# A change to a kernel

A Trainium2 kernel in raw Bass. Each change is traced through the code before it is run; then its result is given, and at the end why.

## The inputs

From the reference program:

~~~python
kernel_name = 'mk_xattn_ffn_d4_seqx_r8_1363f0'
~~~

The reference program's inputs, by name, type and shape:

~~~text
x: float32 [16, 128, 256]
ctx_2048: float32 [16, 128, 256]
mask_1xSxS2_ff0: float32 [1, 128, 128]
mask_BxS2_ff1: float32 [16, 128]
L0_xattn_Wq: float32 [256, 2048]
L0_xattn_bq: float32 [2048]
L0_xattn_Wk: float32 [256, 512]
L0_xattn_bk: float32 [512]
L0_xattn_Wv: float32 [256, 512]
L0_xattn_bv: float32 [512]
L0_xattn_Wo: float32 [2048, 256]
L0_xattn_qn_w: float32 [128]
L0_xattn_kn_w: float32 [128]
L0_ffn_w_gate: float32 [256, 1024]
L0_ffn_w_up: float32 [256, 1024]
L0_ffn_w_down: float32 [1024, 256]
L1_xattn_Wq: float32 [256, 256]
L1_xattn_bq: float32 [256]
L1_xattn_Wk: float32 [256, 256]
L1_xattn_bk: float32 [256]
L1_xattn_Wv: float32 [256, 256]
L1_xattn_bv: float32 [256]
L1_xattn_Wqf: float32 [64, 16]
L1_xattn_Wkf: float32 [64, 16]
L1_xattn_Wo: float32 [256, 256]
L1_xattn_bo: float32 [256]
L1_ffn_wg_router: float32 [32, 256]
L1_ffn_w_gate: float32 [32, 256, 176]
L1_ffn_w_up: float32 [32, 256, 176]
L1_ffn_w_down: float32 [32, 176, 256]
L1_ffn_ws_gate: float32 [256, 352]
L1_ffn_ws_up: float32 [256, 352]
L1_ffn_ws_down: float32 [352, 256]
L2_xattn_wq: float32 [256, 256]
L2_xattn_bq: float32 [256]
L2_xattn_wkv: float32 [512, 256]
L2_xattn_bkv: float32 [512]
L2_xattn_wp: float32 [256, 256]
L2_xattn_bp: float32 [256]
L2_ffn_w_gating: float32 [2, 256, 1024]
L2_ffn_w_linear: float32 [1024, 256]
L3_xattn_Wq: float32 [512, 256]
L3_xattn_Wk: float32 [256, 64]
L3_xattn_Wv: float32 [256, 64]
L3_xattn_Wsk: float32 [256, 64]
L3_xattn_Wsv: float32 [256, 64]
L3_xattn_Wo: float32 [256, 256]
L3_ffn_gate_w: float32 [1024, 256]
L3_ffn_gate_b: float32 [1024]
L3_ffn_val_w: float32 [1024, 256]
L3_ffn_val_b: float32 [1024]
L3_ffn_out_w: float32 [256, 1024]
L3_ffn_out_b: float32 [256]
~~~

## The kernel

This version passes the check below. Parts that the changes do not touch are left out, as marked.

~~~python
import concourse.bass as bass
from concourse import mybir
from contextlib import ExitStack
F32 = mybir.dt.float32
BF16 = mybir.dt.bfloat16
FP8 = mybir.dt.float8e4
I32 = mybir.dt.int32
U32 = mybir.dt.uint32
ALU = mybir.AluOpType
ACT = mybir.ActivationFunctionType
AX = mybir.AxisListType
B, S, H = 16, 128, 256
P = 128
T = B * S
HC = H // P
# ... lines 16 to 36 left out
        self.sem = ctx.enter_context(nc.semaphore(name))
        self.per, self.credit = per, credit
        if isinstance(ctx, Stage):
            ctx.sems.append(self.sem)
    def at(self, t, k=0):
        value = t * self.per + (self.credit + k + 1)
        assert not isinstance(value, int) or value > 0
        return value
def tile_cols(t, width, count=1):
    return bass.ds(t * width, width * count)
def layernorm(nc, mem, name, keep=False, loads=None):
    ctx = Stage(nc)
    with ctx:
        def sb(what, shape, dt=F32):
            return ctx.enter_context(nc.sbuf_tensor(f"{name}_{what}", shape, dt))
        mean, diff, var, rstd, shift = (sb(w, [P, B]) for w in ("mean", "diff", "var", "rstd", "shift"))
        xn = sb("xn", [P, 4, H])
        turned = [ctx.enter_context(nc.psum_tensor(f"{name}_turned{j}", [P, H], F32)) for j in range(4)]
# ... lines 55 to 109 left out
    NH, NKV, D = 16, 4, 128
# ... lines 111 to 114 left out
        def sb(what, shape, dt=F32):
            return ctx.enter_context(nc.sbuf_tensor(f"ga_{what}", shape, dt))
        def bank(what):
            return ctx.enter_context(nc.psum_tensor(f"ga_{what}", [P, 512], F32))
        def signal(what, per=1, credit=0):
            return Signal(ctx, nc, f"ga_{what}", 2 * per, credit)
        w = mem.ga
        xt, ct = sb("xt", [P, 2, HC, P]), sb("ct", [P, 2, HC, P])
        v = sb("v", [P, 2, NKV * D])
        k_tok, k_rms = sb("k_tok", [P, NKV * D]), sb("k_rms", [P, NKV * D])
        kt = sb("kt", [P, 2, NKV, P])
        q_tok = sb("q_tok", [P, 2, G * D])
        qt = sb("qt", [P, 2, G * P])
# ... lines 128 to 130 left out
        score = sb("score", [P, 2, G * P])
# ... lines 132 to 137 left out
        turned, turned_p, mixed, summed = bank("turned"), bank("turned_p"), bank("mixed"), bank("summed")
        scored = [bank(f"scored{j}") for j in range(2)]
# ... lines 140 to 156 left out
        exped = signal("exped", NKV, 2)
# ... lines 158 to 161 left out
        mixed_s = signal("mixed", NKV, 8)
        out_moved = signal("out_moved", NKV, 1)
        summed_s = signal("summed", NKV, 4)
        added = signal("added", 1, 1)
        stat = signal("stat", 1)
        ready = signal("ready")
        LAST = 2 * NKV - 1
        def number(n, last=False):
# ... lines 170 to 225 left out
                def project(t, m, lhs, weight):
                    pe.wait_ge(tok.sem, tok.at(t, m - 2))
                    for c in range(HC):
                        last = pe.matmul(proj[m % 2][:, :], lhs[:, c, :], weight[:, c, :], start=(c == 0), stop=(c == HC - 1))
                    last.then_inc(projected.sem, 1)
# ... lines 231 to 370 left out
                def add(t, b):
                    row = mem.x_tile(t * 2 + b)
                    dve.wait_ge(summed_s.sem, summed_s.at(t, NKV * b + NKV - 1))
                    dve.tensor_tensor(row, row, summed[:, 0:H], ALU.add).then_inc(added.sem, 1)
                    dve.wait_ge(added.sem, added.at(t, b))
                    dve.bn_stats(mem.stats_tile(t * 2 + b), row).then_inc(stat.sem, 1)
# ... lines 377 to 464 left out
    I = 1024
# ... lines 466 to 469 left out
        def sb(what, shape, dt=F32):
            return ctx.enter_context(nc.sbuf_tensor(f"sf_{what}", shape, dt))
        def bank(what):
            return ctx.enter_context(nc.psum_tensor(f"sf_{what}", [P, 512], F32))
        def signal(what, per=1, credit=0):
            return Signal(ctx, nc, f"sf_{what}", per, credit)
# ... lines 476 to 488 left out
        turned = [bank(f"turned{j}") for j in range(2)]
        down = bank("down")
# ... lines 491 to 498 left out
        turn = signal("turn", 2, 2)
        moved = signal("moved", 2, 2)
        downed = signal("downed", 1, 1)
        added = signal("added", 1, 1)
# ... lines 503 to 621 left out
    NH, D, F = 16, 16, 64
    TG = 4
    GT = TG * P
    D1 = D + 1
# ... lines 626 to 628 left out
        def sb(what, shape, dt=F32):
            return ctx.enter_context(nc.sbuf_tensor(f"la_{what}", shape, dt))
        def bank(what):
            return ctx.enter_context(nc.psum_tensor(f"la_{what}", [P, 512], F32))
        def signal(what, per=1, credit=0):
            return Signal(ctx, nc, f"la_{what}", per, credit)
        w = mem.la
        ct = sb("ct", [P, HC, GT])
        qt, kt = sb("qt", [P, HC, GT]), sb("kt", [P, HC, GT])
# ... lines 638 to 641 left out
        own = sb("own", [P, FC, 2, D1])
# ... lines 643 to 648 left out
        value, pair, mix, turned = bank("value"), bank("pair"), bank("mix"), bank("turned")
        NP = 2 * HC + FC
        ready = signal("ready", 4)
# ... lines 652 to 656 left out
        valued = signal("valued", TG, 1)
        v_moved = signal("v_moved", TG, 1)
        paired = signal("paired", TG, 1)
        kv_moved = signal("kv_moved", TG, 1)
        mixed_s = signal("mixed", TG, 1)
        z_step = signal("z_step", 2 * TG)
        normed = signal("normed", TG, 1)
        turn = signal("turn", TG, 1)
        t_moved = signal("t_moved", TG, 1)
        summed = signal("summed", TG, 1)
        biased = signal("biased", TG)
        added = signal("added", TG, 1)
# ... lines 669 to 689 left out
                    def project(n, pairs):
                        pe.wait_ge(moved.sem, moved.at(t, n - 2))
                        for c, (lhs, rhs) in enumerate(pairs):
                            last = pe.matmul(proj[n % 2][:, :], lhs, rhs, start=(c == 0), stop=(c == len(pairs) - 1))
                        last.then_inc(projected.sem, 1)
# ... lines 695 to 835 left out
        def sb(what, shape, dt=F32):
            return ctx.enter_context(nc.sbuf_tensor(f"mr_{what}", shape, dt))
        def bank(what):
            return ctx.enter_context(nc.psum_tensor(f"mr_{what}", [P, 512], F32))
# ... lines 840 to 845 left out
        row = sb("row", [P, 1])
        chosen = sb("chosen", [P, TOPK, B, NE], BF16)
        picks, before = sb("picks", [P, B, NE], BF16), sb("before", [P, B, NE], BF16)
        tri, ones = sb("tri", [P, P], BF16), sb("ones", [P, P], BF16)
        count, tiles, ends, first = (sb(x, [P, NE]) for x in ("count", "tiles", "ends", "first"))
# ... lines 851 to 860 left out
        exped = Signal(ctx, nc, "mr_exped")
        step = Signal(ctx, nc, "mr_step")
        ready = Signal(ctx, nc, "mr_ready")
# ... lines 864 to 968 left out
def moe_dispatch(nc, mem, A):
    RINGS = STAGED
    ctx = Stage(nc)
    with ctx:
        def sb(what, shape, dt=F32):
            return ctx.enter_context(nc.sbuf_tensor(f"md_{what}", shape, dt))
        def bank(what):
            return ctx.enter_context(nc.psum_tensor(f"md_{what}", [P, 512], F32))
        def signal(what, per=1, credit=0):
            return Signal(ctx, nc, f"md_{what}", per, credit)
# ... lines 979 to 990 left out
        turned, down = bank("turned"), bank("down")
        scattered = mem.scattered
        ready = signal("ready")
# ... lines 994 to 998 left out
        turn = signal("turn")
        moved = signal("moved")
        downed = signal("downed")
        added = signal("added")
# ... lines 1003 to 1021 left out
        with nc.Block() as block:
# ... lines 1023 to 1116 left out
            def _(dve):
# ... lines 1118 to 1127 left out
                def add(t):
                    dve.wait_ge(downed.sem, downed.at(t))
                    row = mem.x[:, t, :]
                    dve.tensor_tensor(row, row, down[:, 0:H], ALU.add).then_inc(added.sem, 1)
# ... lines 1132 to 1153 left out
def moe_experts(nc, mem):
    KC = 2
    ctx = Stage(nc)
    with ctx:
        def sb(what, shape, dt=F32):
            return ctx.enter_context(nc.sbuf_tensor(f"me_{what}", shape, dt))
        def bank(what):
            return ctx.enter_context(nc.psum_tensor(f"me_{what}", [P, 512], F32))
        def signal(what, per=1, credit=0):
            return Signal(ctx, nc, f"me_{what}", per, credit)
# ... lines 1164 to 1171 left out
        both = [bank(f"both{j}") for j in range(2)]
        turned_x = [bank(f"turned_x{j}") for j in range(2)]
        down = [bank(f"down{j}") for j in range(2)]
# ... lines 1175 to 1188 left out
        downed = signal("downed", 1, RING)
        y_moved = signal("y_moved", 1, 2)
        LAST = SLOT_TILES - 1
        with nc.Block() as block:
# ... lines 1193 to 1219 left out
            def _(pe):
# ... lines 1221 to 1244 left out
                def go_down(i, j, place):
# ... lines 1246 to 1353 left out
def moe_combine(nc, mem):
    GROUPS = 4
    ctx = Stage(nc)
    with ctx:
        rows = ctx.enter_context(nc.sbuf_tensor("mc_rows", [P, SUMS, B, H], F32))
        read = [Signal(ctx, nc, f"mc_read{g}") for g in range(GROUPS)]
        added = Signal(ctx, nc, "mc_added", per=SUMS)
        stat = Signal(ctx, nc, "mc_stat")
        GT = B // GROUPS
        with nc.Block() as block:
# ... lines 1364 to 1369 left out
            def _(dve):
                for t in range(B):
                    row = mem.x[:, t, :]
# ... lines 1373 to 1378 left out
def quantized_layernorm(nc, mem, name, values, loads=None):
    dt = F32 if values else BF16
    ctx = Stage(nc)
    with ctx:
        def sb(what, shape, dt=F32):
            return ctx.enter_context(nc.sbuf_tensor(f"{name}_{what}", shape, dt))
        mean, diff, var, rstd, shift, top, scale = (sb(w, [P, B]) for w in ("mean", "diff", "var", "rstd", "shift", "top", "scale"))
        xn, shifted, rounded = sb("xn", [P, B, H]), sb("shifted", [P, 4, H]), sb("rounded", [P, 4, H], dt)
        turned = [ctx.enter_context(nc.psum_tensor(f"{name}_turned{j}", [P, H], dt)) for j in range(4)]
# ... lines 1388 to 1391 left out
        topped = Signal(ctx, nc, f"{name}_topped", per=4)
# ... lines 1393 to 1398 left out
        with nc.Block() as block:
# ... lines 1400 to 1408 left out
            def _(dve):
# ... lines 1410 to 1420 left out
                with dve.Fori(0, B // 4) as t:
# ... lines 1422 to 1425 left out
                    for j in range(4):
                        dve.wait_ge(normed.sem, normed.at(t, j))
                        dve.tensor_reduce(top[:, bass.ds(t * 4 + j, 1)], mem.tile(xn, t * 4 + j), AX.X, ALU.max,
                                          apply_absolute_value=True).then_inc(topped.sem, 1)
                dve.wait_ge(topped.sem, B)
                if values:
# ... lines 1432 to 1437 left out
                with dve.Fori(0, B // 4) as t:
# ... lines 1439 to 1442 left out
                    for j in range(4):
# ... lines 1444 to 1446 left out
                        if values:
                            dve.tensor_scalar(rounded[:, j, :], shifted[:, j, :], ROUND, mem.x_step[:, one],
                                              ALU.subtract, ALU.mult).then_inc(xn_ready.sem, 1)
                        else:
                            dve.tensor_scalar(rounded[:, j, :], shifted[:, j, :], ROUND, None, ALU.subtract).then_inc(xn_ready.sem, 1)
                    dve.wait_ge(xn_ready.sem, xn_ready.at(t, 3))
            @block.tensor
            def _(pe):
                pe.sem_inc(turn_done.sem, 4)
                ident = mem.ident if values else mem.ident16
                with pe.Fori(0, B // 4) as t:
                    for j in range(4):
                        pe.wait_ge(xn_ready.sem, xn_ready.at(t, j))
                        pe.wait_ge(moved.sem, moved.at(t, j - 4))
                        for c in range(HC):
                            last = pe.transpose(turned[j][:, c * P:(c + 1) * P], rounded[:, j, c * P:(c + 1) * P], ident[:, :])
                        last.then_inc(turn_done.sem, 1)
            @block.scalar
            def _(act):
                act.sem_inc(moved.sem, 4)
                with act.Fori(0, B // 4) as t:
                    for j in range(4):
                        act.wait_ge(turn_done.sem, turn_done.at(t, j))
                        act.activation(xnt[:, :, bass.ds((t * 4 + j) * P, P)],
                                       turned[j][:, :].rearrange("p (c s) -> p c s", c=HC), ACT.Copy).then_inc(moved.sem, 1)
class QuantizedWeights:
    def __init__(self, nc, ctx, mem, name, pairs, loaded):
        def sb(what, shape, dt=F32):
            return ctx.enter_context(nc.sbuf_tensor(f"{name}_{what}", shape, dt))
        self.pairs, self.ident, self.loaded = pairs, mem.ident, loaded
        self.top, self.step_of, self.per = (sb(w, [P, len(pairs), HC]) for w in ("top", "step_of", "per"))
        self.shifted, self.rounded = sb("shifted", [P, len(pairs), HC, H]), sb("rounded", [P, len(pairs), HC, H])
        self.turned = ctx.enter_context(nc.psum_tensor(f"{name}_turned", [P, 512], F32))
        self.step = Signal(ctx, nc, f"{name}_step")
        self.turn = Signal(ctx, nc, f"{name}_turn")
        self.moved = Signal(ctx, nc, f"{name}_moved")
    def vector(self, dve, i):
# ... lines 1484 to 1497 left out
        for c in range(HC):
            dve.tensor_scalar(self.rounded[:, i, c, :], self.shifted[:, i, c, :], ROUND, step_of[:, i, c:c + 1], ALU.subtract, ALU.mult).then_inc(step.sem, 1)
    def tensor(self, pe, i):
        pe.wait_ge(self.step.sem, 7 * i + 7)
        if i > 0:
            pe.wait_ge(self.moved.sem, i)
        for c in range(HC):
            for r in range(HC):
                block = c * HC + r
                last = pe.transpose(self.turned[:, block * P:(block + 1) * P], self.rounded[:, i, r, c * P:(c + 1) * P], self.ident[:, :])
        last.then_inc(self.turn.sem, 1)
    def scalar(self, act, i):
        _, target = self.pairs[i]
        act.wait_ge(self.turn.sem, i + 1)
        act.activation(target[:, :, :].rearrange("p c n -> p (c n)"), self.turned[:, :], ACT.Copy).then_inc(self.moved.sem, 1)
def quantized_attention(nc, mem):
    NH, D = 16, 16
# ... lines 1515 to 1521 stand in the diff
            return ctx.enter_context(nc.sbuf_tensor(f"qa_{what}", shape, dt))
        def bank(what):
            return ctx.enter_context(nc.psum_tensor(f"qa_{what}", [P, 512], F32))
# ... lines 1525 to 1543 stand in the diff
        qk_moved = signal("qk_moved", 4, 4)
        spread = signal("spread", HC, 2 * HC)
        valued = signal("valued", 1, 2)
# ... lines 1547 to 1594 stand in the diff
                            for c in range(HC):
# ... lines 1596 to 1612 stand in the diff
                    for h in range(UH):
                        last = pe.transpose(turned[k % 2][:, h * P:(h + 1) * P], probs[:, k % 2, h, :], mem.ident[:, :])
                    last.then_inc(turn.sem, 1)
                def mix_up(t, j, k):
                    if k == 0:
                        pe.wait_ge(v_moved.sem, v_moved.at(t, j))
# ... lines 1619 to 1660 stand in the diff
                t = B // 2 - 1
# ... lines 1662 to 1674 stand in the diff
                    act.wait_ge(spread.sem, spread.at(t, HC * (j - 2) + HC - 1))
                    for n, (target, bias) in enumerate(((qt, w.bq), (kt, w.bk))):
                        for m in range(HC):
                            act.activation(target[:, j % 2, m, :], qk[:, (n * HC + m) * P:(n * HC + m + 1) * P], ACT.Identity,
                                           bias=bias[:, m:m + 1]).then_inc(qk_moved.sem, 1)
                def exp(t, j, k):
                    act.wait_ge(lowered.sem, lowered.at(t, j * U + k))
                    act.wait_ge(turn.sem, turn.at(t, j * U + k - 2))
# ... lines 1683 to 1708 stand in the diff
                    batch(t, 1)
# ... lines 1710 to 1724 stand in the diff
                    dve.wait_ge(topped.sem, topped.at(t, n))
                    dve.wait_ge(exped.sem, exped.at(t, n - 2))
                    dve.tensor_tensor(below[:, k % 2, :, :], scored_unit, top[:, k % 2, :].unsqueeze(2).to_broadcast([P, UH, P]),
                                      ALU.subtract).then_inc(lowered.sem, 1)
# ... lines 1729 to 1742 stand in the diff
                    step(2, dve.tensor_reduce(far[:, :], flat, AX.X, ALU.max, apply_absolute_value=True))
                    step(3, dve.tensor_scalar(size[:, :], far[:, :], 1.0 / 127.0, 1e-8, ALU.mult, ALU.max))
                    step(4, dve.reciprocal(per[:, :], size[:, :]))
                    step(5, dve.tensor_scalar(shifted[:, :], flat, per[:, 0:1], ROUND, ALU.mult, ALU.add))
                    dve.wait_ge(turn_o.sem, turn_o.at(t, j - 1))
# ... lines 1748 to 1781 stand in the diff
    WIDTH = 1024
    def __init__(self, nc, ctx, name, pairs, loaded, loads):
        self.pieces = [(a[:, i:i + self.WIDTH], b[:, i:i + self.WIDTH]) for a, b in pairs for i in range(0, a.shape[1], self.WIDTH)]
        self.loaded, self.loads = loaded, loads
        self.small, self.half = (ctx.enter_context(nc.sbuf_tensor(f"{name}_{w}", [P, 2, self.WIDTH], FP8)) for w in ("small", "half"))
        self.over = ctx.enter_context(nc.sbuf_tensor(f"{name}_over", [P, 2, self.WIDTH], BF16))
        self.halved = Signal(ctx, nc, f"{name}_halved")
        self.step = Signal(ctx, nc, f"{name}_step", per=4)
        self.steps = 4 * len(self.pieces)
    def scalar(self, act, i):
        if i == 0:
            act.wait_ge(self.loaded.sem, 16 * self.loads)
        source, _ = self.pieces[i]
        if i >= 2:
            act.wait_ge(self.step.sem, self.step.at(i - 2, 3))
        act.activation(self.half[:, i % 2, :], source, ACT.Copy, scale=0.5, saturate=False).then_inc(self.halved.sem, 1)
    def vector(self, dve, i):
# ... lines 1799 to 1802 left out
        small, half, over = self.small[:, i % 2, :], self.half[:, i % 2, :], self.over[:, i % 2, :]
# ... lines 1804 to 1807 left out
        dve.tensor_scalar(over, half, -E4M3_TOP / 2, None, ALU.min).then_inc(step.sem, 1)
        dve.wait_ge(step.sem, step.at(i, 1))
        dve.scalar_tensor_tensor(over, half, E4M3_TOP / 2, over, ALU.max, ALU.add).then_inc(step.sem, 1)
        dve.wait_ge(step.sem, step.at(i, 2))
        dve.scalar_tensor_tensor(target, over, 2.0, small, ALU.mult, ALU.add).then_inc(step.sem, 1)
def gelu_ffn(nc, mem):
    F = 1024
    FC = F // P
    UC = 2
    U = FC // UC
    TG = 4
    GT = TG * P
    G = B // TG
# ... lines 1821 to 1824 left out
    with ctx:
        def sb(what, shape, dt=BF16):
            return ctx.enter_context(nc.sbuf_tensor(f"gf_{what}", shape, dt))
        def bank(what, banks=1):
            return ctx.enter_context(nc.psum_tensor(f"gf_{what}", [P, banks, 512], F32))
        def signal(what, per=1):
            return Signal(ctx, nc, f"gf_{what}", per)
# ... lines 1832 to 1834 left out
        g = sb("g", [P, DEEP, UC, GT])
        square, cube, part, inner, root, tanh, more, gate, lin, prod, under = (
            sb(x, [P, 2, UC, GT]) for x in ("square", "cube", "part", "inner", "root", "tanh", "more", "gate", "lin", "prod", "under"))
        half = sb("half", [P, 2, UC, GT], FP8)
        small, over = sb("small", [P, 2, FC, GT], FP8), sb("over", [P, 2, FC, GT])
        y = sb("y", [P, TG, H])
        gates, lins = bank("gates", UC), bank("lins", UC)
# ... lines 1842 to 1855 left out
        downed = signal("downed", TG // 2)
        y_moved = signal("y_moved", TG // 2)
        added = signal("added", TG)
        stat = signal("stat", TG)
        with nc.Block() as block:
            @block.tensor
            def _(pe):
# ... lines 1863 to 1882 left out
                def down(q):
# ... lines 1884 to 1955 left out
            def _(dve):
# ... lines 1957 to 2002 left out
                def finish(q):
                    for k in range(TG):
                        row = mem.x[:, q * TG + k, :]
# ... lines 2006 to 2029 left out
QB = 16
NB = S // QB
NG = WH * QB // P
# ... lines 2033 to 2039 left out
def window_projections(nc, mem):
    TG = 4
    GT = TG * P
    NP = 4
    ctx = Stage(nc)
    with ctx:
        def sb(what, shape, dt=F32):
            return ctx.enter_context(nc.sbuf_tensor(f"wp_{what}", shape, dt))
        def bank(what):
            return ctx.enter_context(nc.psum_tensor(f"wp_{what}", [P, 512], F32))
        def signal(what, per=1, credit=0):
            return Signal(ctx, nc, f"wp_{what}", per, credit)
# ... lines 2052 to 2061 left out
        valued = signal("valued", TG, 2)
        v_moved = signal("v_moved", TG, 2)
# ... lines 2064 to 2130 left out
def window_attention(nc, mem):
    U = NB
    LOWS = 4
    LEAD = 2
    UC = NG * P
    ctx = Stage(nc)
    with ctx:
        def sb(what, shape, dt=F32):
            return ctx.enter_context(nc.sbuf_tensor(f"wa_{what}", shape, dt))
        def bank(what):
            return ctx.enter_context(nc.psum_tensor(f"wa_{what}", [P, 512], F32))
        def signal(what, per=1, credit=0):
            return Signal(ctx, nc, f"wa_{what}", 2 * per, credit)
# ... lines 2144 to 2148 left out
        probs, pt = (sb(x, [P, 2, NG, P]) for x in ("probs", "pt"))
        top = sb("top", [P, LOWS, NG])
        HB = NB // 2
        half = sb("half", [P, 2, HB, NG, WD1])
# ... lines 2153 to 2155 left out
        ot = sb("ot", [P, HC, P])
        score = [bank(f"score{j}") for j in range(2)]
        turned = [bank(f"turned{j}") for j in range(2)]
        mix = [bank(f"mix{j}") for j in range(2)]
        turned_o, down = bank("turned_o"), bank("down")
# ... lines 2161 to 2164 left out
        scored = signal("scored", U, 2 * U)
        biased = signal("biased", U, 2)
        topped = signal("topped", U, 2)
        lowered = [signal(f"lowered{j}", U // 2) for j in range(2)]
        exped = signal("exped", U, LOWS)
        turn = signal("turn", U, 2)
        pt_moved = signal("pt_moved", U, 2)
        mixed_s = signal("mixed", U, 2 * U)
        chain = signal("chain", 8, 8)
        placed = [Signal(ctx, nc, f"wa_placed{h}", 32, 16) for h in range(2)]
        token_read = [Signal(ctx, nc, f"wa_token_read{j}", 16) for j in range(2)]
        turn_o = signal("turn_o", 1, 2)
        o_moved = signal("o_moved", 1, 1)
        downed = signal("downed", 1, 1)
        added = signal("added", 1, 1)
# ... lines 2180 to 2194 left out
                def lower(t, j, k):
                    pool.wait_ge(topped.sem, topped.at(t, j * U + k))
                    lower_unit(pool, k).then_inc(lowered[1].sem, 1)
# ... lines 2198 to 2232 left out
                def turn_probs(t, j, k):
                    pe.wait_ge(exped.sem, exped.at(t, j * U + k))
                    pe.wait_ge(pt_moved.sem, pt_moved.at(t, j * U + k - 2))
                    for g in range(NG):
                        last = pe.transpose(turned[k % 2][:, g * P:(g + 1) * P], probs[:, k % 2, g, :], mem.ident[:, :])
                    last.then_inc(turn.sem, 1)
# ... lines 2239 to 2249 left out
                def turn_mixed(t, j):
                    pe.wait_ge(token_read[j % 2].sem, (t + j // 2) * 16 + 16)
                    pe.wait_ge(o_moved.sem, o_moved.at(t, j - 1))
                    for c in range(HC):
                        last = pe.transpose(turned_o[:, c * P:(c + 1) * P], by_token[:, j % 2, c * P:(c + 1) * P], mem.ident[:, :])
                    last.then_inc(turn_o.sem, 1)
                def go_down(t, j):
                    pe.wait_ge(o_moved.sem, o_moved.at(t, j))
                    pe.wait_ge(added.sem, added.at(t, j - 1))
                    for c in range(HC):
                        last = pe.matmul(down[:, 0:H], ot[:, c, :], w.wo[:, c, :], start=(c == 0), stop=(c == HC - 1))
                    last.then_inc(downed.sem, 1)
# ... lines 2262 to 2298 left out
                def exp(t, j, k):
                    act.wait_ge(lowered[k % 2].sem, lowered[k % 2].at(t, (j * U + k) // 2))
                    act.wait_ge(turn.sem, turn.at(t, j * U + k - 2))
                    act.activation(probs[:, k % 2, :, :], low[:, k % LOWS, :, :], ACT.Exp).then_inc(exped.sem, 1)
                def move_probs(t, j, k):
                    act.wait_ge(turn.sem, turn.at(t, j * U + k))
                    act.wait_ge(mixed_s.sem, mixed_s.at(t, j * U + k - 2))
                    act.activation(pt[:, k % 2, :, :].rearrange("p h n -> p (h n)"), turned[k % 2][:, :], ACT.Copy).then_inc(pt_moved.sem, 1)
                def move_mixed(t, j):
                    act.wait_ge(turn_o.sem, turn_o.at(t, j))
                    act.wait_ge(downed.sem, downed.at(t, j - 1))
                    act.activation(ot[:, :, :].rearrange("p c (i q) -> p c i q", q=QB),
                                   turned_o[:, 0:H].rearrange("p (c q i) -> p c i q", c=HC, q=QB), ACT.Copy).then_inc(o_moved.sem, 1)
# ... lines 2312 to 2424 left out
        def sb(what, shape, dt=F32):
            return ctx.enter_context(nc.sbuf_tensor(f"{name}_{what}", shape, dt))
        M = len(matrices)
        self.matrices, self.loaded = matrices, loaded
        self.sums, self.ones = sb("sums", [P, M]), sb("ones", [P, P])
        self.up, self.down = sb("up", [P, M]), sb("down", [P, M])
# ... lines 2431 to 2468 left out
        def sb(what, shape, dt=F32):
            return ctx.enter_context(nc.sbuf_tensor(f"tf_{what}", shape, dt))
        def bank(what, dt=F32):
            return ctx.enter_context(nc.psum_tensor(f"tf_{what}", [P, 2048 // (2 if dt == BF16 else 4)], dt))
        def signal(what, per=1, credit=0):
            return Signal(ctx, nc, f"tf_{what}", per, credit)
# ... lines 2475 to 2479 left out
        rounded = sb("rounded", [P, F], BF16)
# ... lines 2481 to 2484 left out
        turned, down = bank("turned", BF16), bank("down")
        scaled = signal("scaled")
        staged = signal("staged")
        biased = signal("biased")
# ... lines 2489 to 2494 left out
        chain = signal("chain", 6, 12)
        turn = signal("turn", 1, 1)
        moved = signal("moved", 1, 1)
        downed = signal("downed", 1, 1)
        added = signal("added", 1, 1)
# ... lines 2500 to 2639 left out
    def x_tile(self, t):
        return self.tile(self.x, t)
# ... lines 2642 to 2646 left out
        def sb(name, shape, dt=F32):
            return ctx.enter_context(nc.sbuf_tensor(f"moe_{name}", shape, dt))
        mem.xn = sb("xn", [P, B, H])
        mem.slot_to, mem.share = sb("slot_to", [P, B, TOPK], U32), sb("share", [P, B, TOPK])
        mem.fetch, mem.place = (sb(x, [1, SLOT_TILES], I32) for x in ("fetch", "place"))
        mem.moe = w = Memory()
# ... lines 2653 to 2662 left out
        mem.moe_loaded = Signal(ctx, nc, "moe_loaded")
        mem.moe_loads = len(loads)
# ... lines 2665 to 2674 left out
    def sb(name, shape, dt=F32):
        return scope.enter_context(nc.sbuf_tensor(name, shape, dt))
    mem.qa = w = Memory()
    w.wqt, w.wpt = sb("qa_wqt", [P, HC, H]), sb("qa_wpt", [P, HC, H])
    w.wk, w.wv = sb("qa_wk", [P, HC, H]), sb("qa_wv", [P, HC, H])
    w.bq, w.bk = sb("qa_bq", [P, HC]), sb("qa_bk", [P, HC])
    w.bv, w.bp = sb("qa_bv", [P, H]), sb("qa_bp", [P, H])
    mem.gf = w = Memory()
    w.wg, w.wd = sb("gf_wg", [P, 2, HC, 1024], BF16), sb("gf_wd", [P, 8, H], BF16)
    mem.tf = w = Memory()
# ... lines 2685 to 2687 left out
    def sb(name, shape, dt=F32):
        return scope.enter_context(nc.sbuf_tensor(f"wa_{name}", shape, dt))
    mem.wa = w = Memory()
    w.wq, w.wo = sb("wq", [P, 2 * HC, H]), sb("wo", [P, HC, H])
    w.wk, w.wsk, w.wv, w.wsv = sb("wk", [P, HC, P]), sb("wsk", [P, HC, P]), sb("wv", [P, HC, WK * WD]), sb("wsv", [P, HC, WK * WD])
    w.table = sb("table", [P, NB, NG, P])
    w.own = sb("own", [P, NG, P // QB // 2])
# ... lines 2695 to 2701 left out
        def sb(name, shape, dt=F32):
            return ctx.enter_context(nc.sbuf_tensor(f"wa_{name}", shape, dt))
# ... lines 2704 to 2712 left out
        def sb(name, shape, dt=F32):
            return ctx.enter_context(nc.sbuf_tensor(f"tf_{name}", shape, dt))
        w = mem.tf
        mem.xnt16 = sb("xnt16", [P, HC, T], BF16)
        w.bg, w.bv, w.bo = sb("bg", [P, 1024]), sb("bv", [P, 1024]), sb("bo", [P, H])
        mem.tf_loaded = Signal(ctx, nc, "tf_loaded")
        loads = [(w.bg[:, :], A["L3_ffn_gate_b"]), (w.bv[:, :], A["L3_ffn_val_b"]), (w.bo[:, :], A["L3_ffn_out_b"])]
        mem.tf_loads = len(loads)
# ... lines 2721 to 2726 left out
    mem.sf_loads = 3
# ... lines 2728 to 2733 left out
        rows, cols = slice(r * 16, (r + 1) * 16), slice(r * 64, (r + 1) * 64)
# ... lines 2735 to 2737 left out
    mem.la_loads = len(loads)
# ... lines 2739 to 2745 left out
    mem.zero_loads = len(fills)
def program(nc, A, out):
    ctx = ExitStack()
    mem = Memory()
    with ctx:
        def sb(name, shape, dt=F32, scope=ctx):
            return scope.enter_context(nc.sbuf_tensor(name, shape, dt))
        mem.x = sb("x", [P, B, H])
        mem.xnt = sb("xnt", [P, HC, T])
        mem.ctxt = sb("ctxt", [P, HC, T])
        mem.stats = sb("stats", [P, B, 6])
        mem.x_step = sb("x_step", [P, B])
        mem.ident = sb("ident", [P, P])
# ... lines 2759 to 2916 left out
~~~

## The check

Each version is built for the chip and then run in the instruction-level simulator with its race detector on. The run must end, and the outputs must be finite and agree with the reference within bounds. A version can fail by a data race, a semaphore race, a deadlock, NaN or inf, wrong values, a read of memory that it has not written, or a refusal by the build. The simulator fills memory that was never written with NaN and refuses most reads of bytes that still belong to an earlier tile.

## Change 1, to the kernel above

~~~diff
--- before.py
+++ after.py
@@ -1515,7 +1515,8 @@
     D1 = D + 1
     UH = 4
     U = NH // UH
-    UC = U // HC
+    VP = 32
+    SPLIT = P // 2
     ctx = Stage(nc)
     with ctx:
         def sb(what, shape, dt=F32):
@@ -1525,19 +1526,21 @@
         def signal(what, per=1, credit=0):
             return Signal(ctx, nc, f"qa_{what}", 2 * per, credit)
         w = mem.qa
-        own = sb("own", [P, NH // HC, P])
+        own8, own = sb("own8", [P, 2 * UH]), sb("own", [P, UH])
         ct = sb("ct", [P, 2, HC, P])
         qt, kt = sb("qt", [P, 2, HC, P]), sb("kt", [P, 2, HC, P])
-        kd = sb("kd", [P, 2, NH, P])
-        v = sb("v", [P, 2, NH, D1])
+        kd = sb("kd", [P, 2, HC, UH, P])
+        v = sb("v", [P, 2, NH, VP])
         top = sb("top", [P, 2, UH])
-        below, probs, pt = sb("below", [P, 2, UH, P]), sb("probs", [P, 2, UH, P]), sb("pt", [P, 2, UH, P])
+        below, probs, pt = sb("below", [P, 2, UH, P]), sb("probs", [P, 2, UH, P]), sb("pt", [P, U, UH, P])
+        mt = sb("mt", [P, U * P])
         inv, mixed, far, size, per = sb("inv", [P, NH]), sb("mixed", [P, NH, D]), sb("far", [P, 1]), sb("size", [P, 1]), sb("per", [P, 1])
         shifted, rounded = sb("shifted", [P, H]), sb("rounded", [P, H])
         ot = sb("ot", [P, HC, P])
-        score = [bank(f"score{j}") for j in range(2)]
+        score = [bank(f"score{k}") for k in range(U)]
         turned = [bank(f"turned{j}") for j in range(2)]
-        mix, qk, vo, down = bank("mix"), bank("qk"), bank("vo"), bank("down")
+        mix, od = bank("mix"), bank("od")
+        qk = score[0]
         ready = Signal(ctx, nc, "qa_ready")
         staged = signal("staged", 1)
         projected = signal("projected", 1)
@@ -1547,48 +1550,53 @@
         v_moved = signal("v_moved", 1, 1)
         scored = signal("scored", U, 2 * U)
         topped = signal("topped", U, 2)
-        lowered = signal("lowered", U, 2)
+        lowered = signal("lowered", U, U)
         exped = signal("exped", U, 2)
         turn = signal("turn", U, 2)
         pt_moved = signal("pt_moved", U, 2)
         mixed_s = signal("mixed", U, U + 2)
+        mt_moved = signal("mt_moved", 1)
+        backed = signal("backed", 1, 1)
         chain = signal("chain", 7, 7)
         turn_o = signal("turn_o", 1, 1)
-        o_moved = signal("o_moved", 1, 3)
+        o_moved = signal("o_moved", 1)
         downed = signal("downed", 1, 1)
         biased = signal("biased", 1)
-        added = signal("added", 1, 1)
+        added = signal("added", 1, 3)
         stat = signal("stat", 1)
         with nc.Block() as block:
             @block.gpsimd
             def _(pool):
                 pool.memset(v[:, :, :, :], 1.0).then_inc(ready.sem, 1)
-                pool.memset(own[:, :, :], 1.0).then_inc(ready.sem, 1)
+                pool.memset(own8[:, :], 1.0).then_inc(ready.sem, 1)
                 pool.wait_ge(ready.sem, 2)
-                pool.affine_select(out=own[:, :, :], in_=own[:, :, :], compare_op=ALU.is_ge, fill=0.0, base=0,
-                                   pattern=[[-D, NH // HC], [0, P]], channel_multiplier=1).then_inc(ready.sem, 1)
+                pool.affine_select(out=own8[:, :], in_=own8[:, :], compare_op=ALU.is_ge, fill=0.0, base=0,
+                                   pattern=[[-D, 2 * UH]], channel_multiplier=1).then_inc(ready.sem, 1)
                 pool.wait_ge(ready.sem, 3)
-                pool.affine_select(out=own[:, :, :], in_=own[:, :, :], compare_op=ALU.is_ge, fill=0.0, base=D - 1,
-                                   pattern=[[D, NH // HC], [0, P]], channel_multiplier=-1).then_inc(ready.sem, 1)
+                pool.affine_select(out=own8[:, :], in_=own8[:, :], compare_op=ALU.is_ge, fill=0.0, base=D - 1,
+                                   pattern=[[D, 2 * UH]], channel_multiplier=-1).then_inc(ready.sem, 1)
                 pool.wait_ge(ready.sem, 4)
+                pool.tensor_tensor(own[:, :], own8[:, 0:UH], own8[:, UH:2 * UH], ALU.add).then_inc(ready.sem, 1)
+                pool.wait_ge(ready.sem, 5)
                 pool.sem_inc(spread.sem, 2 * HC)
-                n = NH // HC
                 with pool.Fori(0, B // 2) as t:
                     for j in range(2):
                         pool.wait_ge(valued.sem, valued.at(t, j - 2))
                         pool.tensor_copy(ct[:, j, :, :], mem.ctxt[:, :, bass.ds((t * 2 + j) * P, P)]).then_inc(staged.sem, 1)
-                        pool.wait_ge(qk_moved.sem, qk_moved.at(t, 4 * j + 3))
+                        row = mem.x_tile(t * 2 + j)
+                        pool.tensor_tensor(row, row, w.bp[:, :], ALU.add).then_inc(biased.sem, 1)
                         pool.wait_ge(scored.sem, scored.at(t, (j - 2) * U + U - 1))
                         for c in range(HC):
-                            pool.tensor_tensor(kd[:, j, c * n:(c + 1) * n, :], kt[:, j, c, :].unsqueeze(1).to_broadcast([P, n, P]),
-                                               own[:, :, :], ALU.mult).then_inc(spread.sem, 1)
+                            pool.wait_ge(qk_moved.sem, qk_moved.at(t, 4 * j + HC + c))
+                            pool.tensor_tensor(kd[:, j, c, :, :], kt[:, j, c, :].unsqueeze(1).to_broadcast([P, UH, P]),
+                                               own[:, :].unsqueeze(2).to_broadcast([P, UH, P]), ALU.mult).then_inc(spread.sem, 1)
             @block.tensor
             def _(pe):
-                for s, n in ((valued, 2), (scored, 2 * U), (turn, 2), (mixed_s, U + 2), (turn_o, 1), (downed, 1)):
-                    pe.sem_inc(s.sem, n)
-                pe.wait_ge(ready.sem, 4)
+                for s in (valued, scored, turn, mixed_s, backed, turn_o, downed):
+                    pe.sem_inc(s.sem, s.credit)
                 def project(t, j):
                     pe.wait_ge(qk_moved.sem, qk_moved.at(t, 4 * j - 1))
+                    pe.wait_ge(lowered.sem, lowered.at(t, (j - 1) * U))
                     cols = bass.ds((t * 2 + j) * P, P)
                     for n, (weight, source) in enumerate(((w.wqt, mem.xnt), (w.wk, mem.ctxt))):
                         for m in range(HC):
@@ -1596,17 +1604,21 @@
                                 last = pe.matmul(qk[:, (n * HC + m) * P:(n * HC + m + 1) * P], weight[:, c, m * P:(m + 1) * P], source[:, c, cols],
                                                  start=(c == 0), stop=(c == HC - 1))
                     last.then_inc(projected.sem, 1)
+                def values(t, j):
                     pe.wait_ge(staged.sem, staged.at(t, j))
-                    pe.wait_ge(o_moved.sem, o_moved.at(t, j - 3))
+                    pe.wait_ge(added.sem, added.at(t, j - 3))
                     for c in range(HC):
-                        last = pe.matmul(vo[:, 0:H], ct[:, j % 2, c, :], w.wv[:, c, :], start=(c == 0), stop=(c == HC - 1))
+                        last = pe.matmul(od[:, H:2 * H], ct[:, j % 2, c, :], w.wv[:, c, :], start=(c == 0), stop=(c == HC - 1))
                     last.then_inc(valued.sem, 1)
-                def scores(t, j, k):
-                    if k == 0:
-                        pe.wait_ge(spread.sem, spread.at(t, HC * j + HC - 1))
-                    pe.wait_ge(lowered.sem, lowered.at(t, j * U + k - 2))
-                    pe.matmul(score[k % 2][:, :], qt[:, j % 2, k // UC, :], kd[:, j % 2, k * UH:(k + 1) * UH, :],
-                              start=True, stop=True).then_inc(scored.sem, 1)
+                def scores(t, j, c):
+                    pe.wait_ge(spread.sem, spread.at(t, HC * j + c))
+                    if c == 0:
+                        pe.wait_ge(qk_moved.sem, qk_moved.at(t, 4 * j + 3))
+                    pe.wait_ge(lowered.sem, lowered.at(t, (j - 1) * U + 2 * c + 1))
+                    for half in range(2):
+                        rows = slice(half * SPLIT, (half + 1) * SPLIT)
+                        pe.matmul(score[2 * c + half][:, :], qt[rows, j % 2, c, :], kd[rows, j % 2, c, :, :],
+                                  start=True, stop=True).then_inc(scored.sem, 1)
                 def turn_probs(t, j, k):
                     pe.wait_ge(exped.sem, exped.at(t, j * U + k))
                     pe.wait_ge(pt_moved.sem, pt_moved.at(t, j * U + k - 2))
@@ -1619,42 +1631,56 @@
                         pe.wait_ge(chain.sem, chain.at(t, 7 * (j - 1) + 1))
                     pe.wait_ge(pt_moved.sem, pt_moved.at(t, j * U + k))
                     for h in range(UH):
-                        g = k * UH + h
-                        last = pe.matmul(mix[:, g * D1:(g + 1) * D1], pt[:, k % 2, h, :], v[:, j % 2, g, :], start=True, stop=True)
+                        last = pe.matmul(mix[32 * h:32 * h + 32, k * P:(k + 1) * P], v[:, j % 2, k * UH + h, :], pt[:, k, h, :], start=True, stop=True)
                     last.then_inc(mixed_s.sem, 1)
-                def turn_mixed(t, j, ahead=2):
+                def turn_back(t, j):
+                    pe.wait_ge(mt_moved.sem, mt_moved.at(t, j))
+                    for k in range(U):
+                        last = pe.transpose(mix[:, k * P:(k + 1) * P], mt[:, k * P:(k + 1) * P], mem.ident[:, :])
+                    last.then_inc(backed.sem, 1)
+                def turn_mixed(t, j, final=False):
                     pe.wait_ge(chain.sem, chain.at(t, 7 * j + 6))
-                    pe.wait_ge(v_moved.sem, v_moved.at(t, j + ahead))
+                    if final:
+                        pe.wait_ge(added.sem, added.at(t, j - 1))
+                    else:
+                        pe.wait_ge(v_moved.sem, v_moved.at(t, j + 2))
                     for c in range(HC):
-                        last = pe.transpose(vo[:, H + c * P:H + (c + 1) * P], rounded[:, c * P:(c + 1) * P], mem.ident[:, :])
+                        last = pe.transpose(od[:, c * P:(c + 1) * P], rounded[:, c * P:(c + 1) * P], mem.ident[:, :])
                     last.then_inc(turn_o.sem, 1)
                 def go_down(t, j):
                     pe.wait_ge(o_moved.sem, o_moved.at(t, j))
-                    pe.wait_ge(added.sem, added.at(t, j - 1))
                     for c in range(HC):
-                        last = pe.matmul(down[:, 0:H], ot[:, c, :], w.wpt[:, c, :], start=(c == 0), stop=(c == HC - 1))
+                        last = pe.matmul(od[:, 0:H], ot[:, c, :], w.wpt[:, c, :], start=(c == 0), stop=(c == HC - 1))
                     last.then_inc(downed.sem, 1)
-                def batch(t, j, first=False, final=False):
-                    for k in range(U):
-                        if k < U - 1:
-                            scores(t, j, k + 1)
-                        elif not final:
-                            scores(t, j + 1, 0)
-                        turn_probs(t, j, k)
-                        if k > 0:
-                            mix_up(t, j, k - 1)
-                        elif not first:
-                            mix_up(t, j - 1, U - 1)
-                        if k == 0 and not final:
-                            project(t, j + 1)
-                        if k == 2 and not first:
-                            turn_mixed(t, j - 1, 1 if final else 2)
-                        if k == 3 and not first:
-                            go_down(t, j - 1)
+                def batch(t, j, before=2, final=False):
+                    turn_probs(t, j, 0)
+                    if before >= 1:
+                        mix_up(t, j - 1, U - 1)
+                    if before >= 2:
+                        go_down(t, j - 2)
+                    if not final:
+                        project(t, j + 1)
+                    turn_probs(t, j, 1)
+                    if before >= 1:
+                        turn_back(t, j - 1)
+                    if not final:
+                        scores(t, j + 1, 0)
+                        values(t, j + 1)
+                    turn_probs(t, j, 2)
+                    mix_up(t, j, 0)
+                    mix_up(t, j, 1)
+                    turn_probs(t, j, 3)
+                    mix_up(t, j, 2)
+                    if before >= 1:
+                        turn_mixed(t, j - 1, final)
+                    if not final:
+                        scores(t, j + 1, 1)
                 project(0, 0)
+                values(0, 0)
                 scores(0, 0, 0)
-                batch(0, 0, first=True)
-                batch(0, 1)
+                scores(0, 0, 1)
+                batch(0, 0, before=0)
+                batch(0, 1, before=1)
                 with pe.Fori(1, B // 2 - 1) as t:
                     batch(t, 0)
                     batch(t, 1)
@@ -1662,13 +1688,14 @@
                 batch(t, 0)
                 batch(t, 1, final=True)
                 mix_up(t, 1, U - 1)
-                pe.wait_ge(o_moved.sem, o_moved.at(t, 0))
-                turn_mixed(t, 1, 0)
+                go_down(t, 0)
+                turn_back(t, 1)
+                turn_mixed(t, 1, final=True)
                 go_down(t, 1)
             @block.scalar
             def _(act):
-                for s, n in ((qk_moved, 4), (exped, 2), (pt_moved, 2), (o_moved, 3)):
-                    act.sem_inc(s.sem, n)
+                for s in (qk_moved, exped, pt_moved):
+                    act.sem_inc(s.sem, s.credit)
                 def move_qk(t, j):
                     act.wait_ge(projected.sem, projected.at(t, j))
                     act.wait_ge(scored.sem, scored.at(t, (j - 2) * U + U - 1))
@@ -1683,26 +1710,35 @@
                     act.activation(probs[:, k % 2, :, :], below[:, k % 2, :, :], ACT.Exp, scale=D ** -0.5).then_inc(exped.sem, 1)
                 def move_probs(t, j, k):
                     act.wait_ge(turn.sem, turn.at(t, j * U + k))
-                    act.wait_ge(mixed_s.sem, mixed_s.at(t, j * U + k - 2))
-                    act.activation(pt[:, k % 2, :, :].rearrange("p h n -> p (h n)"), turned[k % 2][:, :], ACT.Copy).then_inc(pt_moved.sem, 1)
+                    act.wait_ge(mixed_s.sem, mixed_s.at(t, (j - 1) * U + k))
+                    act.activation(pt[:, k, :, :].rearrange("p h n -> p (h n)"), turned[k % 2][:, :], ACT.Copy).then_inc(pt_moved.sem, 1)
+                def move_mix(t, j):
+                    act.wait_ge(mixed_s.sem, mixed_s.at(t, j * U + U - 1))
+                    act.wait_ge(backed.sem, backed.at(t, j - 1))
+                    act.activation(mt[:, :], mix[:, :], ACT.Copy).then_inc(mt_moved.sem, 1)
                 def move_mixed(t, j):
                     act.wait_ge(turn_o.sem, turn_o.at(t, j))
                     act.wait_ge(downed.sem, downed.at(t, j - 1))
-                    act.activation(ot[:, :, :].rearrange("p c n -> p (c n)"), vo[:, H:2 * H], ACT.Copy).then_inc(o_moved.sem, 1)
-                def batch(t, j, first=False, final=False):
-                    for k in range(U):
-                        move_probs(t, j, k)
-                        if k < U - 1:
-                            exp(t, j, k + 1)
-                        elif not final:
-                            exp(t, j + 1, 0)
-                        if k == 0 and not final:
-                            move_qk(t, j + 1)
-                        if k == 2 and not first:
-                            move_mixed(t, j - 1)
+                    act.activation(ot[:, :, :].rearrange("p c n -> p (c n)"), od[:, 0:H], ACT.Copy).then_inc(o_moved.sem, 1)
+                def batch(t, j, before=True, final=False):
+                    move_probs(t, j, 0)
+                    if before:
+                        move_mix(t, j - 1)
+                    exp(t, j, 1)
+                    if not final:
+                        move_qk(t, j + 1)
+                    move_probs(t, j, 1)
+                    exp(t, j, 2)
+                    move_probs(t, j, 2)
+                    exp(t, j, 3)
+                    move_probs(t, j, 3)
+                    if not final:
+                        exp(t, j + 1, 0)
+                    if before:
+                        move_mixed(t, j - 1)
                 move_qk(0, 0)
                 exp(0, 0, 0)
-                batch(0, 0, first=True)
+                batch(0, 0, before=False)
                 batch(0, 1)
                 with act.Fori(1, B // 2 - 1) as t:
                     batch(t, 0)
@@ -1710,15 +1746,16 @@
                 t = B // 2 - 1
                 batch(t, 0)
                 batch(t, 1, final=True)
+                move_mix(t, 1)
                 move_mixed(t, 1)
             @block.vector
             def _(dve):
-                for s, n in ((topped, 2), (lowered, 2), (v_moved, 1), (chain, 7), (added, 1)):
-                    dve.sem_inc(s.sem, n)
-                dve.wait_ge(ready.sem, 4)
+                for s in (topped, lowered, v_moved, chain, added):
+                    dve.sem_inc(s.sem, s.credit)
+                dve.wait_ge(ready.sem, 1)
                 def lower(t, j, k):
                     n = j * U + k
-                    scored_unit = score[k % 2][:, :].rearrange("p (h n) -> p h n", h=UH)
+                    scored_unit = score[k][:, :].rearrange("p (h n) -> p h n", h=UH)
                     dve.wait_ge(scored.sem, scored.at(t, n))
                     dve.wait_ge(lowered.sem, lowered.at(t, n - 2))
                     dve.tensor_reduce(top[:, k % 2, :], scored_unit, AX.X, ALU.max).then_inc(topped.sem, 1)
@@ -1729,14 +1766,14 @@
                 def move_value(t, j):
                     dve.wait_ge(valued.sem, valued.at(t, j))
                     dve.wait_ge(mixed_s.sem, mixed_s.at(t, (j - 2) * U + U - 1))
-                    dve.tensor_tensor(v[:, j % 2, :, 0:D], vo[:, 0:H].rearrange("p (h d) -> p h d", h=NH),
+                    dve.tensor_tensor(v[:, j % 2, :, 0:D], od[:, H:2 * H].rearrange("p (h d) -> p h d", h=NH),
                                       w.bv[:, :].rearrange("p (h d) -> p h d", h=NH), ALU.add).then_inc(v_moved.sem, 1)
                 def round_mixed(t, j):
-                    sums = mix[:, 0:NH * D1].rearrange("p (h d) -> p h d", h=NH)
+                    sums = mix[:, :].rearrange("p (h d) -> p h d", h=NH)
                     def step(k, ins):
                         ins.then_inc(chain.sem, 1)
                         dve.wait_ge(chain.sem, chain.at(t, 7 * j + k))
-                    dve.wait_ge(mixed_s.sem, mixed_s.at(t, j * U + U - 1))
+                    dve.wait_ge(backed.sem, backed.at(t, j))
                     step(0, dve.reciprocal(inv[:, :], sums[:, :, D]))
                     step(1, dve.tensor_tensor(mixed[:, :, :], sums[:, :, 0:D], inv[:, :].unsqueeze(2).to_broadcast([P, NH, D]), ALU.mult))
                     flat = mixed[:, :, :].rearrange("p h d -> p (h d)")
@@ -1748,34 +1785,33 @@
                     step(6, dve.tensor_scalar(rounded[:, :], shifted[:, :], ROUND, size[:, 0:1], ALU.subtract, ALU.mult))
                 def add(t, j):
                     row = mem.x_tile(t * 2 + j)
-                    dve.tensor_tensor(row, row, w.bp[:, :], ALU.add).then_inc(biased.sem, 1)
                     dve.wait_ge(biased.sem, biased.at(t, j))
                     dve.wait_ge(downed.sem, downed.at(t, j))
-                    dve.tensor_tensor(row, row, down[:, 0:H], ALU.add).then_inc(added.sem, 1)
+                    dve.tensor_tensor(row, row, od[:, 0:H], ALU.add).then_inc(added.sem, 1)
                     dve.wait_ge(added.sem, added.at(t, j))
                     dve.bn_stats(mem.stats_tile(t * 2 + j), row).then_inc(stat.sem, 1)
-                def batch(t, j, first=False, final=False):
-                    for k in range(U):
-                        if k < U - 1:
-                            lower(t, j, k + 1)
-                        elif not final:
-                            lower(t, j + 1, 0)
-                        if k == 0 and not first:
-                            round_mixed(t, j - 1)
-                        if k == 1 and not final:
-                            move_value(t, j + 1)
-                        if k == 3 and not first:
-                            add(t, j - 1)
+                def batch(t, j, before=2, final=False):
+                    lower(t, j, 1)
+                    if before >= 2:
+                        add(t, j - 2)
+                    lower(t, j, 2)
+                    if before >= 1:
+                        round_mixed(t, j - 1)
+                    lower(t, j, 3)
+                    if not final:
+                        move_value(t, j + 1)
+                        lower(t, j + 1, 0)
                 move_value(0, 0)
                 lower(0, 0, 0)
-                batch(0, 0, first=True)
-                batch(0, 1)
+                batch(0, 0, before=0)
+                batch(0, 1, before=1)
                 with dve.Fori(1, B // 2 - 1) as t:
                     batch(t, 0)
                     batch(t, 1)
                 t = B // 2 - 1
                 batch(t, 0)
                 batch(t, 1, final=True)
+                add(t, 0)
                 round_mixed(t, 1)
                 add(t, 1)
 class Float8Weights:
~~~

### Trace

1. Hunks in order.
 - Setup: `UC` goes; `VP = 32` and `SPLIT = 64` come. `own` shrinks to [P,4], built from `own8` [P,8]. `kd` becomes [P,2,2,4,128], `v` is padded to 32 columns, `pt` has four slots, `mt` [P,512] is new. Banks: `score` x4, `turned` x2, `mix`, `od`; `qk` aliases `score[0]`.
 - Signals: `lowered` credit 4, `mt_moved` and `backed` new, `o_moved` credit 0, `added` credit 3.
 - Pool: new mask, bias add into the `x` row, `spread` per chunk.
 - PE: half-row scores, transposed `mix_up`, `turn_back`, `values` split off, new batch order.
 - ACT: `move_mix`, new order. DVE: `ready` wait of 1, `score[k]`, padded sums, bias add gone, `add` two tiles late.

2. Space. PSUM: 4+2+1+1 = 8 banks, exactly the eight available. SBUF bytes per partition: `own` 4096 to 48 with `own8`; `kd` 16384 to 8192; `v` 2176 to 4096; `pt` 4096 to 8192; `mt` +2048. The net is 4176 bytes less.

3. Mask. The two selects keep p-16g >= 0 and 15+16g-p >= 0, so `own8[p,g]` is 1 for g = p//16. The add gives `own[p,h]` = 1 when (p//16)%4 == h. Rows 0..63 of chunk c hold heads 8c..8c+3, rows 64..127 heads 8c+4..8c+7. `score[2c+half]` therefore holds heads 4(2c+half)+h, as unit k needs. K=64 at partitions 0 and 64 is a legal row tile. Could the two row tiles collide in PSUM? The Trainium skill's PSUM page forbids different row tiles in one bank at once; these go to two different banks.

4. Transposed mix. lhsT `v[:, j%2, 4k+h, :]` is [128,32], rhs `pt[:, k, h, :]` is [128,128], output partitions 32h..32h+31 and columns 128k.. . Starts 0, 32, 64, 96 are the column-tile starts that the TensorE page admits. Sixteen matmuls cover all 128x512 before `move_mix` reads them. Each is a lone `start=True` group, so clearing bits of older columns loses no data. After `turn_back`, column 128k+32h+d on the query's partition is head 4k+h, element d. `"p (h d)"` with h=16 gives d=32, `0:D` are values and `D`=16 is a ones column, hence the sum.

5. Who writes the ones in `v` before PE reads them, now that PE has no `ready` wait? Pool memsets all of `v` as the first increment. DVE waits `ready` 1, then `move_value` raises `v_moved`, and PE waits that. Could the `own8` memset supply the first increment? Each Q7 core finishes its share of one instruction before the next, and completion needs all eight cores, so the first memset completes first. Later mask steps wait 2, 3, 4 and 5.

6. Pool body. `qk_moved.at(t, 4*j+HC+c)` is the (3+c)th of four ACT increments, the k output for m=c, so `kt[:, j, c]` is written. Overwriting `kd` waits `scored` of tile n-2, unit 3. `w.bp` and `x` are now read by Pool; the loading lines are left out, so that load ordering cannot be examined. DVE's add to the row waits `biased.at(t, j)`, so Pool's write comes first. Both Pool operands are in SBUF.

7. Integer waits at t=0: `lowered.at(0,-4)` = 1, `added.at(0,-3)` = 1, `mixed_s.at(0,-4)` = 3, `mixed_s.at(0,-5)` = 2, `scored.at(0,-5)` = 4, `backed.at(0,-1)` = 1. All are positive and within credits 4, 3, 6, 6, 8 and 1, each given by the engine that later increments. `s.credit` exists on `Signal`. `o_moved` is never asked below tile 0: `go_down(t, -2)` starts at t=1, value 2-2+1 = 1.

8. `score[0]` shared with `qk`. `project(n+1)` waits all `qk_moved` of n and `lowered` unit 0 of n, so DVE has finished the bank. `scores(n+1, 0)` waits `qk_moved` index 3, so ACT has emptied it. Banks 1 to 3 are guarded by `lowered` units 1 and 3. Closed.

9. `mix` and `mt`. `move_mix(n)` waits `mixed_s` unit 3 and `backed(n-1)`; `turn_back(n)` waits `mt_moved(n)`; `round_mixed(n)` waits `backed(n)`; `mix_up(n+1, 0)` waits `chain` step 1 of n, the last read of `mix`. The cycle is strict, with no two engines in the bank at once. `pt[k]` reuse waits `mixed_s` of n-1, unit k.

10. `od`, the densest sharing. In batch n PE writes it by `go_down(n-2)`, `values(n+1)`, `turn_mixed(n-1)`.
 - `go_down(n-2)`: `o_moved(n-2)` ends the ACT read; `turn_mixed(n-2)` in batch n-1 waited `v_moved(n)`; `values(n)` waited `added(n-3)`. The removed `added` wait is thus covered.
 - `values(n+1)`: `added.at` gives tile n-2.
 - `turn_mixed(n-1)`: `v_moved(n+1)`, and `added(n-2)` from above.
 - ACT reads after `turn_o(n-1)`; the next PE write is `go_down(n-1)`, behind `o_moved`.

11. Is `values(0,1)` in the first batch a race against `move_value(0,0)`, with no `turn_mixed` before it? PE has already waited `exped(0,0,0)`, hence `lowered(0,0,0)`. DVE issues `move_value(0,0)` before that lower, and its queue is strict FIFO; the lower pair also waits `topped` in between, and the read of `od` is over by then. `values(0,2)` has the same chain through `lowered(0,1,0)`, issued after `move_value(0,1)`.

12. Deadlock, middle batch n. PE `turn_probs` 0 needs `exped(n,0)`, issued at ACT's batch n-1 end. `go_down(n-2)` needs `move_mixed(n-2)`, also there. `project` needs `lowered(n,0)` from DVE's previous batch. ACT `exp` 1 needs `lower(n,1)`, DVE's first item; `move_mix` needs only `mix_up(n-1,3)`. `turn_back` releases `round_mixed`. `scores(n+1,0)` needs `move_qk`, after `exp` 1, then Pool. `values` needs `add(n-2)`, which needs the earlier `go_down`. `lower(n,3)` needs `exped(n,1)` only. `mix_up(n,0)` needs `round_mixed` step 1; the `turn_o(n-2)` that step 6 needs is from batch n-1. `turn_mixed` needs `move_value(n+1)`, fed by `values`. `exp(n+1,0)` needs `lower(n+1,0)`, fed by `scores(n+1,0)`. Every edge goes back.

13. Tail. Batch 15: `turn_mixed(14)` waits `added(13)`, DVE's second item there; `v_moved(15)` was waited by `mix_up(15,0)`. Then PE: `mix_up(15,3)`, `go_down(14)`, `turn_back(15)`, `turn_mixed(15)` behind `added(14)`, `go_down(15)`. DVE: `add(14)`, `round_mixed(15)`, `add(15)`. ACT: `move_mixed(14)`, `move_mix(15)`, `move_mixed(15)` behind `downed(14)`. The orders agree, and all 16 tiles are added once.

14. No fault found. The riskiest new access is `values` into `od[:, H:2*H]` beside `add`'s read of the other half; `pe.wait_ge(added.sem, added.at(t, j - 3))` closes it. Remaining doubt lies in the first-trip FIFO reliance and the unseen load of `w.bp`. The forecast is that the version passes.

Verdict before the run: it passes the check (chance of passing: 86 in 100).

### Result

The version passed the check. It also gave the right result on a Trainium2 chip.

## Why change 1 passed

A near version failed with a data race:

~~~text
PsumBankConflict: PSUM bank conflict (core 0): PE WRITE(qa_score0) and the earlier Activation READ(qa_score0) both use PSUM bank 0, partitions 0-31, and nothing orders them: the earlier instruction is Activation instruction #1470 and engine PE is only synchronized with Activation instructions through #1469.
Prior Instruction I-9942 : ACT Activation out=[dt.float32@qa_kt_set+128:[[512, 128], [1, 128]]] in=[dt.float32@qa_score0_set+384:[[512, 128], [1, 128]], dt.float32@qa_bk_set+1:[[2, 128], [1, 1]], 1, 0] func=ActivationFunctionType.Identity  update:S[qa_qk_moved]++1
[cut]
~~~

From that version to this one:

~~~diff
--- before.py
+++ after.py
@@ -1613,4 +1613,6 @@
                 def scores(t, j, c):
                     pe.wait_ge(spread.sem, spread.at(t, HC * j + c))
+                    if c == 0:
+                        pe.wait_ge(qk_moved.sem, qk_moved.at(t, 4 * j + 3))
                     pe.wait_ge(lowered.sem, lowered.at(t, (j - 1) * U + 2 * c + 1))
                     for half in range(2):
~~~

The tightest place is bank 0, since `qk = score[0]`. ACT empties it in four activations, each incrementing `qk_moved`. Pool builds chunk c of `kd` after `qk_moved.at(t, 4 * j + HC + c)`, so for c = 0 it has waited only for the third. PE's `spread.at(t, HC * j)` therefore says nothing of the fourth. `lowered` concerns the previous tile, and `project` writes the bank before those activations.

The line that keeps it right is `pe.wait_ge(qk_moved.sem, qk_moved.at(t, 4 * j + 3))` under `if c == 0`. The near version lacks exactly that. Its message names a PE write of `qa_score0` against an ACT read at offset 384 with bias `qa_bk` +1, which is n = 1, m = 1, the fourth activation. PE was synchronized through #1469 and the read is #1470, one increment short.

For c = 1 no such wait is needed, because `score[2]` and `score[3]` are not the `qk` bank. The deciding rule, that two engines must not touch one PSUM bank and quadrant unordered, is in the message and in the Trainium skill's PSUM page. Before the change `qk` had its own bank, and Pool waited for `4 * j + 3`.

The trace in hindsight. The forecast was right. Step 8 decided it: "`scores(n+1, 0)` waits `qk_moved` index 3, so ACT has emptied it". Step 12 is false twice. "`lower(n,3)` needs `exped(n,1)` only": the code also waits for `scored` of unit 3 and for `lowered` of unit 1. "`move_mix` needs only `mix_up(n-1,3)`": it also waits for `backed(n-2)`. All of these come earlier, so the conclusion stands. Step 14 ranks `values` above the bank that really broke in the near version. Step 6 left the load of `w.bp` to left-out lines, and step 11 rested on DVE's FIFO order; the simulator's race detector reported neither, and the chip result was right.

To carry over. When a PSUM bank is given a second use and a coarse wait is split into finer ones, check that the next writer of the bank still waits for its last reader, not merely for the data that it needs.
